# Embedding-bag pooling by one-hot count matmuls, between two dense MLPs

A Trainium2 kernel in raw Bass, and a series of changes to it. Each change is traced through the code, then its result is given.

For each of 26 tables, Pool splits every bag index into a quotient and remainder by ROWS = 98, Vector turns them into one-hot rows in chunks of up to ten pairs, and the tensor engine multiplies the one-hots into counts that Scalar copies to `counts`. The tensor engine then multiplies the counts with the table, which Vector has split into three bf16 parts held in `tab` and `res`, and Vector adds the three sums into `pooled`. Sync loads the tables into two alternating buffers. The dense MLP runs before the table loop and the output MLP after it, partly in buffers the loop also uses. Every engine runs its own program, and counting semaphores such as `onehot_ready`, `group_ready`, `parts_ready`, `slot_done` and `acc_free` order them.

## The reference

~~~python
import numpy as np
import jax
import jax.numpy as jnp
def _softmax(x, axis=-1):
    return jax.nn.softmax(x, axis=axis)
def _gelu(x):
    return jax.nn.gelu(x, approximate=True)
def _silu(x):
    return jax.nn.silu(x)
def _sigmoid(x):
    return jax.nn.sigmoid(x)
def _layernorm(x, axis=-1, eps=1e-05):
    m = jnp.mean(x, axis=axis, keepdims=True)
    v = jnp.var(x, axis=axis, keepdims=True)
    return (x - m) / jnp.sqrt(v + eps)
def _scatter_add(tgt, idx, src, axis=0):
    return tgt.at[idx].add(src)
def _segment_sum(src, seg, n):
    return jax.ops.segment_sum(src, seg, n)
kernel_name = 'mk_rec_standalone_d1_rec_r8_f362c4'
def setup_inputs(seed: int=0):
    np.random.seed(seed)
    _w = jnp.asarray
    def _rec_inputs():
        import jax
        import jax.numpy as jnp
        _rk = jax.random.key(seed)
        r_dense_features = -0.000520686 + 1.00062 * jax.random.normal(jax.random.fold_in(_rk, 1), (512, 512), jnp.float32)
        r_sparse_features = jax.random.randint(jax.random.fold_in(_rk, 2), (26, 512, 50), 0, 12500, jnp.int32)
        return (r_dense_features, r_sparse_features)
    r_dense_features, r_sparse_features = _rec_inputs()
    def _L0_rec_setup():
        import jax, jax.numpy as jnp
        import numpy as np
        NUM_TABLES = 26
        NUM_EMB = 12500
        EMB_DIM = 64
        DENSE_DIM = 512
        BATCH = 512
        BAG = 50
        HIDDEN_OUT = 512
        def _mlp(x, w1, b1, w2, b2):
            h = jax.nn.relu(x @ w1.T + b1)
            return jax.nn.relu(h @ w2.T + b2)
        key = jax.random.key(seed)
        ks = jax.random.split(key, 12)
        dense_features = jax.random.normal(ks[0], (BATCH, DENSE_DIM), dtype=jnp.float32)
        sparse_features = jax.random.randint(ks[1], (NUM_TABLES, BATCH, BAG), 0, NUM_EMB, dtype=jnp.int64)
        emb_tables = jax.random.normal(ks[2], (NUM_TABLES, NUM_EMB, EMB_DIM), dtype=jnp.float32) * 0.01
        d_w1 = jax.random.normal(ks[3], (DENSE_DIM, DENSE_DIM), dtype=jnp.float32) * (1.0 / np.sqrt(DENSE_DIM))
        d_b1 = jnp.zeros((DENSE_DIM,), dtype=jnp.float32)
        d_w2 = jax.random.normal(ks[4], (EMB_DIM, DENSE_DIM), dtype=jnp.float32) * (1.0 / np.sqrt(DENSE_DIM))
        d_b2 = jnp.zeros((EMB_DIM,), dtype=jnp.float32)
        feat_dim = EMB_DIM * NUM_TABLES + EMB_DIM
        o_w1 = jax.random.normal(ks[5], (HIDDEN_OUT, feat_dim), dtype=jnp.float32) * (1.0 / np.sqrt(feat_dim))
        o_b1 = jnp.zeros((HIDDEN_OUT,), dtype=jnp.float32)
        o_w2 = jax.random.normal(ks[6], (1, HIDDEN_OUT), dtype=jnp.float32) * (1.0 / np.sqrt(HIDDEN_OUT))
        o_b2 = jnp.zeros((1,), dtype=jnp.float32)
        return dict(dense_features=dense_features, sparse_features=sparse_features, emb_tables=emb_tables, d_w1=d_w1, d_b1=d_b1, d_w2=d_w2, d_b2=d_b2, o_w1=o_w1, o_b1=o_b1, o_w2=o_w2, o_b2=o_b2)
    _L0_rec_all = _L0_rec_setup()
    _L0_rec_in = {k: v for k, v in _L0_rec_all.items() if k in ('emb_tables', 'd_w1', 'd_b1', 'd_w2', 'd_b2', 'o_w1', 'o_b1', 'o_w2', 'o_b2')}
    del _L0_rec_all
    return {'r_dense_features': r_dense_features, 'r_sparse_features': r_sparse_features, 'L0_rec_emb_tables': _L0_rec_in['emb_tables'], 'L0_rec_d_w1': _L0_rec_in['d_w1'], 'L0_rec_d_b1': _L0_rec_in['d_b1'], 'L0_rec_d_w2': _L0_rec_in['d_w2'], 'L0_rec_d_b2': _L0_rec_in['d_b2'], 'L0_rec_o_w1': _L0_rec_in['o_w1'], 'L0_rec_o_b1': _L0_rec_in['o_b1'], 'L0_rec_o_w2': _L0_rec_in['o_w2'], 'L0_rec_o_b2': _L0_rec_in['o_b2']}
def reference(r_dense_features, r_sparse_features, L0_rec_emb_tables, L0_rec_d_w1, L0_rec_d_b1, L0_rec_d_w2, L0_rec_d_b2, L0_rec_o_w1, L0_rec_o_b1, L0_rec_o_w2, L0_rec_o_b2):
    import jax
    import jax.numpy as jnp
    def _L0_rec_ref(dense_features, sparse_features, emb_tables, d_w1, d_b1, d_w2, d_b2, o_w1, o_b1, o_w2, o_b2):
        import jax, jax.numpy as jnp
        import numpy as np
        NUM_TABLES = 26
        NUM_EMB = 12500
        EMB_DIM = 64
        DENSE_DIM = 512
        BATCH = 512
        BAG = 50
        HIDDEN_OUT = 512
        def _mlp(x, w1, b1, w2, b2):
            h = jax.nn.relu(x @ w1.T + b1)
            return jax.nn.relu(h @ w2.T + b2)
        dense_x = _mlp(dense_features, d_w1, d_b1, d_w2, d_b2)
        pooled = jax.vmap(lambda tbl, idx: jnp.take(tbl, idx, axis=0).sum(axis=1))(emb_tables, sparse_features)
        B = dense_features.shape[0]
        emb_x = jnp.transpose(pooled, (1, 0, 2)).reshape(B, -1)
        features = jnp.concatenate([dense_x, emb_x], axis=1)
        logits = _mlp(features, o_w1, o_b1, o_w2, o_b2)
        return logits
    y = _L0_rec_ref(r_dense_features, r_sparse_features, L0_rec_emb_tables, L0_rec_d_w1, L0_rec_d_b1, L0_rec_d_w2, L0_rec_d_b2, L0_rec_o_w1, L0_rec_o_b1, L0_rec_o_w2, L0_rec_o_b2)
    return y
_drawn_inputs = setup_inputs
def setup_inputs(seed=0):
    import zlib
    import numpy as np
    out = dict(_drawn_inputs(seed))
    spreads = {'L0_rec_d_b1': (0.0, 0.1), 'L0_rec_d_b2': (0.0, 0.1), 'L0_rec_o_b1': (0.0, 0.1)}
    factors = {}
    for name, (base, spread) in spreads.items():
        noise = np.random.default_rng([zlib.crc32(name.encode()), seed]).standard_normal(out[name].shape)
        drawn = base * np.exp(spread * noise) if base else spread * noise
        out[name] = jnp.asarray(drawn.astype(out[name].dtype))
    for name, factor in factors.items():
        out[name] = (out[name] * factor).astype(out[name].dtype)
    return out
~~~

## The kernel

This version passes the check below.

~~~python
from contextlib import ExitStack
import concourse.bass as bass
from concourse import mybir
def embedding_bag_mlp_program(nc, dense_T, bag_index, tables, d_w1T, d_b1, d_w2T, d_b2,
                              o_w1T, o_b1, o_w2T, o_b2, logits):
    fp32, bf16 = mybir.dt.float32, mybir.dt.bfloat16
    ALU = mybir.AluOpType
    ACT = mybir.ActivationFunctionType
    AX = mybir.AxisListType
    P = 128
    T, V, E = tables.shape
    DD, B = dense_T.shape
    HID = o_w1T.shape[1]
    BAG = 50
    ROWS = -(-V // P)
    LAST = V - (P - 1) * ROWS
    HALF = P // 2
    SLOT = P
    NSLOT = B // SLOT
    PAIRS = SLOT // 2
    GROUP = 512 // ROWS
    CHUNK = 2 * GROUP
    GROUPS = [(q, min(GROUP, PAIRS - q)) for q in range(0, PAIRS, GROUP)]
    CHUNKS = [(q, min(CHUNK, PAIRS - q)) for q in range(0, PAIRS, CHUNK)]
    NC, NG = len(CHUNKS), len(GROUPS)
    AHEAD = 3
    PIECES = 7
    PW = ROWS // PIECES * E
    PIECE_AT = {(1, 1): 0, (1, 4): 1, (2, 0): 2, (2, 3): 3, (2, 5): 4, (3, 1): 5, (3, 4): 6}
    MAGIC = 1.5 * 2.0 ** 23
    KD, KH, KF = DD // P, HID // P, T * E // P
    assert ROWS % PIECES == 0 and T % 2 == 0 and NSLOT % 2 == 0 and NSLOT * NC % 2 == 0
    assert NSLOT * NG % 2 == 0 and BAG <= HALF
    ctx = ExitStack()
    with ctx:
        def sb(name, shape, dt):
            return ctx.enter_context(nc.sbuf_tensor(name, shape, dt))
        def pb(name, shape, dt=fp32):
            return ctx.enter_context(nc.psum_tensor(name, shape, dt))
        def sem(name):
            return ctx.enter_context(nc.semaphore(name))
        tab = [sb(f"table{i}", [P, ROWS * E], fp32) for i in range(2)]
        res = [sb(f"residual{i}", [P, ROWS * E], fp32) for i in range(2)]
        counts = [sb(f"counts{i}", [P, SLOT * ROWS], bf16) for i in range(2)]
        oh_hi = [sb(f"onehot_hi{i}", [P, CHUNK, P], bf16) for i in range(4)]
        oh_lo = [sb(f"onehot_lo{i}", [P, CHUNK, ROWS], bf16) for i in range(4)]
        pooled = sb("pooled", [P, NSLOT * T * E], fp32)
        idx = [sb(f"bag_index{i}", [P, B // 2], fp32) for i in range(2)]
        hi2 = [sb(f"hi_twice{i}", [P, B // 2, 2], bf16) for i in range(2)]
        lo2 = [sb(f"lo_twice{i}", [P, B // 2, 2], bf16) for i in range(2)]
        quot, hi_f = (sb(n, [P, B // 2], fp32) for n in ("quotient", "hi_float"))
        inv_rows = sb("inverse_rows", [P, 1], fp32)
        ramp = sb("ramp", [P, P], bf16)
        ident = sb("ident", [P, P], fp32)
        part_sum = [sb(f"part_sum{i}", [P, E], fp32) for i in range(2)]
        dense_x = sb("dense_x", [E, B], fp32)
        b_d1 = sb("bias_d1", [P, KH], fp32)
        b_d2 = sb("bias_d2", [E, 1], fp32)
        b_o1 = sb("bias_o1", [P, KH], fp32)
        b_o2 = sb("bias_o2", [1, 1], fp32)
        w_o2 = sb("weight_o2", [P, KH], fp32)
        out_row = hi_f[0:1, :], quot[0:1, :]
        parts = [x[:, :].bitcast(bf16) for x in tab]
        parts_h = [x.rearrange("p (w h) -> p w h", h=2) for x in parts]
        res_h = [x[:, :].bitcast(bf16).rearrange("p (w h) -> p w h", h=2) for x in res]
        pooled_s = pooled[:, :].rearrange("p (s f) -> p s f", s=NSLOT)
        xT = res[1][:, 0:KD * B].rearrange("p (k n) -> p k n", k=KD)
        w_d1 = res[1][:, KD * B:KD * (B + HID)].rearrange("p (k n) -> p k n", k=KD)
        w_d2 = res[1][:, KD * (B + HID):KD * (B + HID) + KH * E].rearrange("p (k n) -> p k n", k=KH)
        h_d = pooled[:, 0:KH * B].rearrange("p (k n) -> p k n", k=KH)
        KW = (ROWS * E) // HID
        w_a = tab[0][:, 0:KW * HID].rearrange("p (k n) -> p k n", k=KW)
        w_b = res[0][:, 0:(KF - KW) * HID].rearrange("p (k n) -> p k n", k=KF - KW)
        w_dense = res[0][0:E, (KF - KW) * HID:(KF - KW + 1) * HID]
        h_o = res[1][:, 0:KH * B].rearrange("p (k n) -> p k n", k=KH)
        KC = (KF + 1) // 2
        feat = [counts[k // KC][:, :].bitcast(fp32)[:, (k % KC) * B:(k % KC + 1) * B] for k in range(KF)]
        w_feat = [w_a[:, k, :] if k < KW else w_b[:, k - KW, :] for k in range(KF)]
        ps_cnt = [pb(f"ps_counts{i}", [P, 2, 512]) for i in range(2)]
        ps_acc = [pb(f"ps_pooled{i}", [P, 512]) for i in range(2)]
        ps_mlp = [pb(f"ps_mlp{i}", [P, 512]) for i in range(2)]
        constants = sem("constants")
        tails_zero = sem("tails_zero")
        table_loaded = [sem(f"table_loaded{i}") for i in range(2)]
        index_loaded = [sem(f"index_loaded{i}") for i in range(2)]
        index_split = sem("index_split")
        onehot_ready = sem("onehot_ready")
        group_ready = sem("group_ready")
        counts_ready = sem("counts_ready")
        residual_ready = sem("residual_ready")
        parts_ready = sem("parts_ready")
        slot_done = sem("slot_done")
        reduced = sem("reduced")
        acc_free = sem("acc_free")
        dense_loaded = sem("dense_loaded")
        weights_loaded = sem("weights_loaded")
        mlp_ready = sem("mlp_ready")
        mlp_used = sem("mlp_used")
        feat_ready = sem("feat_ready")
        feat_used = [sem(f"feat_used{i}") for i in range(2)]
        out_stored = sem("out_stored")
        GT, CT = NSLOT * NG, NSLOT * NC
        LOADS = 3 * 16
        LOOPS = T // 2 - 1
        def groups_before(s, c):
            return s * NG + min(2 * c, NG)
        block = ctx.enter_context(nc.Block())
        @block.sync
        def _(sp):
            def load_table(t, i):
                for p0, p1 in ((0, 112), (112, P - 1)):
                    sp.dma_start(tab[i][p0:p1, :],
                                 tables[t, p0 * ROWS:p1 * ROWS, :].rearrange("(p r) e -> p (r e)", r=ROWS)
                                 ).then_inc(table_loaded[i], 16)
                sp.dma_start(tab[i][P - 1:P, 0:LAST * E],
                             tables[t, (P - 1) * ROWS:V, :].rearrange("(p r) e -> p (r e)", p=1)
                             ).then_inc(table_loaded[i], 16)
            sp.wait_ge(tails_zero, 2)
            load_table(0, 0)
            with nc.allow_non_contiguous_dma(reason="bias columns, once"):
                for dst, src in ((xT, dense_T.rearrange("(k p) n -> p k n", p=P)),
                                 (w_d1, d_w1T.rearrange("(k p) n -> p k n", p=P)),
                                 (w_d2, d_w2T.rearrange("(k p) n -> p k n", p=P)),
                                 (b_d1[:, :], d_b1.rearrange("(k p) -> p k", p=P)),
                                 (b_d2[:, :], d_b2.rearrange("(p n) -> p n", n=1)),
                                 (b_o1[:, :], o_b1.rearrange("(k p) -> p k", p=P)),
                                 (b_o2[:, :], o_b2.rearrange("(p n) -> p n", n=1)),
                                 (w_o2[:, :], o_w2T.rearrange("(k p) n -> p (k n)", p=P))):
                    sp.dma_start(dst, src).then_inc(dense_loaded, 16)
            load_table(1, 1)
            with sp.Fori(0, LOOPS) as u:
                sp.wait_ge(slot_done, u * (2 * NSLOT) + NSLOT)
                load_table(u * 2 + 2, 0)
                sp.wait_ge(slot_done, u * (2 * NSLOT) + 2 * NSLOT)
                load_table(u * 2 + 3, 1)
            sp.wait_ge(slot_done, (T - 1) * NSLOT)
            for dst, src in ((w_a, o_w1T[E:E + KW * P, :].rearrange("(k p) n -> p k n", p=P)),
                             (w_b, o_w1T[E + KW * P:, :].rearrange("(k p) n -> p k n", p=P)),
                             (w_dense, o_w1T[0:E, :])):
                sp.dma_start(dst, src).then_inc(weights_loaded, 16)
            sp.wait_ge(mlp_used, 2 * KH + 3)
            for h in range(2):
                sp.dma_start(logits[h * (B // 2):(h + 1) * (B // 2), :].rearrange("b n -> n b"), out_row[h]
                             ).then_inc(out_stored, 16)
            sp.wait_ge(out_stored, 32)
        @block.gpsimd
        def _(pool):
            nc.gpsimd.iota(ramp[:, :], pattern=[[1, P]], base=0, channel_multiplier=0,
                           allow_small_or_imprecise_dtypes=True).then_inc(constants, 1)
            nc.gpsimd.memset(ident[:, :], 0.0).then_inc(constants, 1)
            pool.wait_ge(constants, 2)
            nc.gpsimd.affine_select(out=ident[:, :], in_=ident[:, :], compare_op=ALU.not_equal, fill=1.0,
                                    base=0, pattern=[[-1, P]], channel_multiplier=1).then_inc(constants, 1)
            nc.gpsimd.memset(inv_rows[:, :], 1.0 / ROWS)
            pool.drain()
            def load_index(t, i):
                pool.dma_start(idx[i][:, :], bag_index[t, :, :]).then_inc(index_loaded[i], 16)
            def split_index(t, i, turn, load):
                two = [P, B // 2, 2]
                pool.wait_ge(index_loaded[i], turn * 16 + 16)
                nc.gpsimd.tensor_tensor(quot[:, :], idx[i][:, :], inv_rows[:, :].broadcast_to([P, B // 2]), ALU.mult)
                pool.drain()
                nc.gpsimd.tensor_scalar(hi_f[:, :], quot[:, :], -(ROWS - 1) / (2.0 * ROWS), None, ALU.add)
                pool.drain()
                nc.gpsimd.tensor_scalar(quot[:, :], hi_f[:, :], MAGIC, None, ALU.add)
                pool.drain()
                nc.gpsimd.tensor_scalar(hi_f[:, :], quot[:, :], -MAGIC, None, ALU.add)
                pool.drain()
                nc.gpsimd.tensor_scalar(quot[:, :], hi_f[:, :], -float(ROWS), None, ALU.mult)
                pool.drain()
                if not (isinstance(t, int) and t < 2):
                    pool.wait_ge(onehot_ready, t * CT - CT)
                nc.gpsimd.tensor_tensor(lo2[i][:, :, :], idx[i][:, :].unsqueeze(2).broadcast_to(two),
                                        quot[:, :].unsqueeze(2).broadcast_to(two), ALU.add
                                        ).then_inc(index_split, 1)
                nc.gpsimd.tensor_copy(hi2[i][:, :, :], hi_f[:, :].unsqueeze(2).broadcast_to(two)
                                      ).then_inc(index_split, 1)
                pool.drain()
                if load:
                    load_index(t + 2, i)
            load_index(0, 0)
            load_index(1, 1)
            split_index(0, 0, 0, True)
            split_index(1, 1, 0, True)
            with pool.Fori(1, LOOPS) as u:
                split_index(u * 2, 0, u, True)
                split_index(u * 2 + 1, 1, u, True)
            split_index(T - 2, 0, LOOPS, False)
            split_index(T - 1, 1, LOOPS, False)
        @block.vector
        def _(dve):
            def onehots(t, i, n):
                k, c = divmod(n, NC)
                q0, m = CHUNKS[c]
                if n == 0:
                    dve.wait_ge(index_split, t * 2 + 2)
                if n >= 4 or not isinstance(t, int) or t >= 1:
                    dve.wait_ge(group_ready, t * GT + groups_before(*divmod(n - 3, NC)))
                col = k * PAIRS + q0
                for dst, src, w in ((oh_hi[n % 4], hi2[i], P), (oh_lo[n % 4], lo2[i], ROWS)):
                    shape = [P, m, w // 2, 2]
                    last = nc.vector.tensor_tensor(
                        dst[:, 0:m, :].rearrange("p m (w two) -> p m w two", two=2),
                        src[:, col:col + m, :].unsqueeze(2).broadcast_to(shape),
                        ramp[:, 0:w].rearrange("p (w two) -> p w two", two=2).unsqueeze(1).broadcast_to(shape),
                        ALU.is_equal)
                last.then_inc(onehot_ready, 1)
            def residual(t, i, x, turn):
                if x == 0:
                    dve.wait_ge(table_loaded[i], turn * LOADS + LOADS)
                w = slice(x * PW, (x + 1) * PW)
                nc.vector.tensor_tensor(res[i][:, w], tab[i][:, w], parts_h[i][:, w, 1], ALU.subtract
                                        ).then_inc(residual_ready, 1)
            def last_part(t, i, x):
                w = slice(x * PW, (x + 1) * PW)
                dve.wait_ge(residual_ready, t * PIECES + x + 1)
                nc.vector.tensor_tensor(parts_h[i][:, w, 0], res[i][:, w], res_h[i][:, w, 1], ALU.subtract
                                        ).then_inc(parts_ready, 1)
            def pool_slot(t, k):
                s = t * NSLOT + k
                acc = ps_acc[k % 2]
                dve.wait_ge(slot_done, s + 1)
                nc.vector.tensor_reduce(part_sum[k % 2][:, :], acc[:, 0:2 * E].rearrange("p (e h) -> p e h", h=2),
                                        AX.X, ALU.add).then_inc(reduced, 1)
                dve.wait_ge(reduced, s + 1)
                nc.vector.tensor_tensor(pooled_s[:, k, bass.ds(t * E, E)], part_sum[k % 2][:, :], acc[:, 2 * E:3 * E],
                                        ALU.add).then_inc(acc_free, 1)
            def table(t, i, turn_next, last):
                for k in range(NSLOT):
                    for p in range(NC):
                        n = (k + 1) * NC + AHEAD + p
                        x = None if last else PIECE_AT.get((k, p))
                        if x is not None:
                            residual(t + 1, 1 - i, x, turn_next)
                        if n < CT:
                            onehots(t, i, n)
                        elif not last:
                            onehots(t + 1, 1 - i, n - CT)
                        if x is not None:
                            last_part(t + 1, 1 - i, x)
                    pool_slot(t, k)
            nc.vector.memset(part_sum[0][:, :], 0.0).then_inc(acc_free, 2)
            for i in range(2):
                nc.vector.memset(tab[i][96:P, LAST * E:], 0.0).then_inc(tails_zero, 1)
            dve.wait_ge(constants, 1)
            for n in range(NC + AHEAD):
                onehots(0, 0, n)
                if n >= 2 and n < 9:
                    residual(0, 0, n - 2, 0)
                    last_part(0, 0, n - 2)
            dve.wait_ge(mlp_used, KH + 1)
            with dve.Fori(0, LOOPS) as u:
                table(u * 2, 0, u, False)
                table(u * 2 + 1, 1, u + 1, False)
            table(T - 2, 0, LOOPS, False)
            table(T - 1, 1, None, True)
            for k in range(1, KF, 2):
                dve.wait_ge(feat_ready, k + 1)
                nc.vector.tensor_copy(feat[k], ps_mlp[1][:, :]).then_inc(feat_used[1], 1)
        @block.scalar
        def _(act):
            def copy_counts(t, n):
                k, g = divmod(n, NG)
                q0, m = GROUPS[g]
                out = counts[k % 2][:, :].rearrange("p (h x) -> p h x", h=2)
                act.wait_ge(group_ready, t * GT + n + 1)
                nc.scalar.activation(out[:, :, q0 * ROWS:(q0 + m) * ROWS], ps_cnt[n % 2][:, :, 0:m * ROWS],
                                     ACT.Copy).then_inc(counts_ready, 1)
            def relu(dst, ps, bias, n):
                act.wait_ge(mlp_ready, n)
                nc.scalar.activation(dst, ps, ACT.Relu, bias=bias).then_inc(mlp_used, 1)
            def table(t, last):
                for n in range(NG, GT):
                    copy_counts(t, n)
                if not last:
                    for n in range(NG):
                        copy_counts(t + 1, n)
            for n in range(NG):
                copy_counts(0, n)
            act.wait_ge(dense_loaded, 8 * 16)
            for m in range(KH):
                relu(h_d[:, m, :], ps_mlp[m % 2][:, :], b_d1[:, m:m + 1], m + 1)
            relu(dense_x[:, :], ps_mlp[KH % 2][0:E, :], b_d2[:, :], KH + 1)
            with act.Fori(0, LOOPS) as u:
                table(u * 2, False)
                table(u * 2 + 1, False)
            table(T - 2, False)
            table(T - 1, True)
            for k in range(0, KF, 2):
                act.wait_ge(feat_ready, k + 1)
                nc.scalar.activation(feat[k], ps_mlp[0][:, :], ACT.Copy).then_inc(feat_used[0], 1)
            for m in range(KH):
                relu(h_o[:, m, :], ps_mlp[m % 2][:, :], b_o1[:, m:m + 1], KH + 1 + m + 1)
            for h in range(2):
                relu(out_row[h], ps_mlp[KH % 2][0:1, h * (B // 2):(h + 1) * (B // 2)], b_o2[:, :], 2 * KH + 2)
        @block.tensor
        def _(pe):
            def count_group(t, n):
                k, g = divmod(n, NG)
                q0, m = GROUPS[g]
                c = g // 2
                ch = k * NC + c
                pe.wait_ge(onehot_ready, t * CT + ch + 1)
                if n >= 2 or not isinstance(t, int) or t >= 1:
                    pe.wait_ge(counts_ready, t * GT + n - 1)
                for q in range(m):
                    for h in range(2):
                        j = slice(h * HALF, h * HALF + BAG)
                        x = q0 + q - CHUNKS[c][0]
                        last = nc.tensor.matmul(ps_cnt[n % 2][:, h, q * ROWS:(q + 1) * ROWS],
                                                oh_hi[ch % 4][j, x, :], oh_lo[ch % 4][j, x, :],
                                                start=True, stop=True)
                last.then_inc(group_ready, 1)
            def accumulate(t, i, k, l0, l1):
                acc = ps_acc[k % 2]
                cnt = counts[k % 2][:, :].rearrange("p (b l) -> p b l", l=ROWS)
                if l0 == 0:
                    if k == 0:
                        pe.wait_ge(parts_ready, t * PIECES + PIECES)
                    pe.wait_ge(counts_ready, t * GT + (k + 1) * NG)
                    pe.wait_ge(acc_free, t * NSLOT + k + 1)
                for l in range(l0, l1):
                    e = slice(l * E, (l + 1) * E)
                    nc.tensor.matmul(acc[:, 0:2 * E], cnt[:, :, l], parts[i][:, 2 * l * E:2 * (l + 1) * E],
                                     start=(l == 0), stop=(l == ROWS - 1), skip_group_check=True)
                    last = nc.tensor.matmul(acc[:, 2 * E:3 * E], cnt[:, :, l], res_h[i][:, e, 1],
                                            start=False, stop=(l == ROWS - 1), skip_group_check=True)
                if l1 == ROWS:
                    last.then_inc(slot_done, 1)
            def table(t, i, last):
                for k in range(NSLOT):
                    for g in range(NG):
                        n = (k + 1) * NG + g
                        if n < GT:
                            count_group(t, n)
                        elif not last:
                            count_group(t + 1, n - GT)
                        accumulate(t, i, k, g * ROWS // NG, (g + 1) * ROWS // NG)
            def layer(ps, lhs, rhs, n):
                if n >= 3:
                    pe.wait_ge(mlp_used, n - 2)
                for k, (a, b) in enumerate(zip(lhs, rhs)):
                    last = nc.tensor.matmul(ps, a, b, start=(k == 0), stop=(k == len(lhs) - 1))
                last.then_inc(mlp_ready, 1)
            for n in range(NG):
                count_group(0, n)
            pe.wait_ge(dense_loaded, 8 * 16)
            for m in range(KH):
                layer(ps_mlp[m % 2][:, :], [w_d1[:, k, m * P:(m + 1) * P] for k in range(KD)],
                      [xT[:, k, :] for k in range(KD)], m + 1)
            pe.wait_ge(mlp_used, KH)
            layer(ps_mlp[KH % 2][0:E, :], [w_d2[:, k, :] for k in range(KH)],
                  [h_d[:, k, :] for k in range(KH)], KH + 1)
            with pe.Fori(0, LOOPS) as u:
                table(u * 2, 0, False)
                table(u * 2 + 1, 1, False)
            table(T - 2, 0, False)
            table(T - 1, 1, True)
            pe.wait_ge(acc_free, T * NSLOT + 2)
            pe.wait_ge(constants, 3)
            pe.wait_ge(mlp_used, KH + 1)
            for k in range(KF):
                if k >= 2:
                    pe.wait_ge(feat_used[k % 2], k // 2)
                for s in range(NSLOT):
                    last = nc.tensor.transpose(ps_mlp[k % 2][:, s * P:(s + 1) * P],
                                               pooled_s[:, s, k * P:(k + 1) * P], ident[:, :])
                last.then_inc(feat_ready, 1)
            pe.wait_ge(weights_loaded, 3 * 16)
            pe.wait_ge(feat_used[0], (KF + 1) // 2)
            pe.wait_ge(feat_used[1], KF // 2)
            for m in range(KH):
                c = slice(m * P, (m + 1) * P)
                layer(ps_mlp[m % 2][:, :], [w_dense[:, c]] + [w[:, c] for w in w_feat],
                      [dense_x[:, :]] + feat, KH + 1 + m + 1)
            pe.wait_ge(mlp_used, 2 * KH + 1)
            layer(ps_mlp[KH % 2][0:1, :], [w_o2[:, k:k + 1] for k in range(KH)],
                  [h_o[:, k, :] for k in range(KH)], 2 * KH + 2)
def kernel(r_dense_features, r_sparse_features, L0_rec_emb_tables, L0_rec_d_w1, L0_rec_d_b1, L0_rec_d_w2,
           L0_rec_d_b2, L0_rec_o_w1, L0_rec_o_b1, L0_rec_o_w2, L0_rec_o_b2):
    import concourse.bacc as bacc
    import numpy as np
    from concourse.bass_utils import run_bass_kernel_spmd
    a = np.asarray
    sparse = a(r_sparse_features)
    tables, batch, bag = sparse.shape
    by_pair = sparse.reshape(tables, batch // 128, 2, 64, bag).transpose(0, 2, 4, 1, 3)
    by_pair = np.pad(by_pair, ((0, 0), (0, 0), (0, 64 - bag), (0, 0), (0, 0)))
    arrays = {
        "dense_T": a(r_dense_features).T,
        "bag_index": by_pair.reshape(tables, 128, batch // 2),
        "tables": a(L0_rec_emb_tables),
        "d_w1T": a(L0_rec_d_w1).T,
        "d_b1": a(L0_rec_d_b1),
        "d_w2T": a(L0_rec_d_w2).T,
        "d_b2": a(L0_rec_d_b2),
        "o_w1T": a(L0_rec_o_w1).T,
        "o_b1": a(L0_rec_o_b1),
        "o_w2T": a(L0_rec_o_w2).T,
        "o_b2": a(L0_rec_o_b2),
    }
    arrays = {n: np.ascontiguousarray(x) for n, x in arrays.items()}
    nc = bacc.Bacc("TRN2", target_bir_lowering=False, num_devices=1)
    args = [nc.dram_tensor(n, x.shape, mybir.dt.from_np(x.dtype), kind="ExternalInput").ap()
            for n, x in arrays.items()]
    out = nc.dram_tensor("logits", (batch, 1), mybir.dt.float32, kind="ExternalOutput").ap()
    embedding_bag_mlp_program(nc, *args, out)
    r = run_bass_kernel_spmd(nc, [arrays], core_ids=[0])
    return r.results[0]["logits"]
~~~

## The check

Each version is built for the chip and then run in the instruction-level simulator with its race detector on. The run must end, and the outputs must be finite and agree with the reference within bounds. A version can fail by a data race (a PSUM bank conflict among them), a semaphore race, a deadlock, NaN or inf, wrong values, a read of memory that it has not written, or a refusal by the build. The simulator fills memory that was never written with NaN and refuses most reads of bytes that still belong to an earlier tile.

## Change 1, to the kernel above

~~~diff
--- before.py
+++ after.py
@@ -23,7 +23,7 @@
     GROUPS = [(q, min(GROUP, PAIRS - q)) for q in range(0, PAIRS, GROUP)]
     CHUNKS = [(q, min(CHUNK, PAIRS - q)) for q in range(0, PAIRS, CHUNK)]
     NC, NG = len(CHUNKS), len(GROUPS)
-    AHEAD = 3
+    AHEAD = 2
     PIECES = 7
     PW = ROWS // PIECES * E
     PIECE_AT = {(1, 1): 0, (1, 4): 1, (2, 0): 2, (2, 3): 3, (2, 5): 4, (3, 1): 5, (3, 4): 6}
@@ -42,8 +42,8 @@
         tab = [sb(f"table{i}", [P, ROWS * E], fp32) for i in range(2)]
         res = [sb(f"residual{i}", [P, ROWS * E], fp32) for i in range(2)]
         counts = [sb(f"counts{i}", [P, SLOT * ROWS], bf16) for i in range(2)]
-        oh_hi = [sb(f"onehot_hi{i}", [P, CHUNK, P], bf16) for i in range(4)]
-        oh_lo = [sb(f"onehot_lo{i}", [P, CHUNK, ROWS], bf16) for i in range(4)]
+        oh_hi = [sb(f"onehot_hi{i}", [P, CHUNK, P], bf16) for i in range(2)]
+        oh_lo = [sb(f"onehot_lo{i}", [P, CHUNK, ROWS], bf16) for i in range(2)]
         pooled = sb("pooled", [P, NSLOT * T * E], fp32)
         idx = [sb(f"bag_index{i}", [P, B // 2], fp32) for i in range(2)]
         hi2 = [sb(f"hi_twice{i}", [P, B // 2, 2], bf16) for i in range(2)]
@@ -127,12 +127,14 @@
                                  (b_o2[:, :], o_b2.rearrange("(p n) -> p n", n=1)),
                                  (w_o2[:, :], o_w2T.rearrange("(k p) n -> p (k n)", p=P))):
                     sp.dma_start(dst, src).then_inc(dense_loaded, 16)
-            load_table(1, 1)
+            def during(t, i):
+                sp.wait_ge(slot_done, t * NSLOT)
+                load_table(t + 1, 1 - i)
             with sp.Fori(0, LOOPS) as u:
-                sp.wait_ge(slot_done, u * (2 * NSLOT) + NSLOT)
-                load_table(u * 2 + 2, 0)
-                sp.wait_ge(slot_done, u * (2 * NSLOT) + 2 * NSLOT)
-                load_table(u * 2 + 3, 1)
+                during(u * 2, 0)
+                during(u * 2 + 1, 1)
+            sp.wait_ge(slot_done, (T - 2) * NSLOT)
+            load_table(T - 1, 1)
             sp.wait_ge(slot_done, (T - 1) * NSLOT)
             for dst, src in ((w_a, o_w1T[E:E + KW * P, :].rearrange("(k p) n -> p k n", p=P)),
                              (w_b, o_w1T[E + KW * P:, :].rearrange("(k p) n -> p k n", p=P)),
@@ -145,6 +147,8 @@
             sp.wait_ge(out_stored, 32)
         @block.gpsimd
         def _(pool):
+            nc.gpsimd.memset(tab[0][96:P, LAST * E:], 0.0).then_inc(constants, 1)
+            nc.gpsimd.memset(tab[1][96:P, LAST * E:], 0.0).then_inc(constants, 1)
             nc.gpsimd.iota(ramp[:, :], pattern=[[1, P]], base=0, channel_multiplier=0,
                            allow_small_or_imprecise_dtypes=True).then_inc(constants, 1)
             nc.gpsimd.memset(ident[:, :], 0.0).then_inc(constants, 1)
@@ -194,10 +198,10 @@
                 q0, m = CHUNKS[c]
                 if n == 0:
                     dve.wait_ge(index_split, t * 2 + 2)
-                if n >= 4 or not isinstance(t, int) or t >= 1:
-                    dve.wait_ge(group_ready, t * GT + groups_before(*divmod(n - 3, NC)))
+                if n >= 2 or not isinstance(t, int) or t >= 1:
+                    dve.wait_ge(group_ready, t * GT + groups_before(*divmod(n - 1, NC)))
                 col = k * PAIRS + q0
-                for dst, src, w in ((oh_hi[n % 4], hi2[i], P), (oh_lo[n % 4], lo2[i], ROWS)):
+                for dst, src, w in ((oh_hi[n % 2], hi2[i], P), (oh_lo[n % 2], lo2[i], ROWS)):
                     shape = [P, m, w // 2, 2]
                     last = nc.vector.tensor_tensor(
                         dst[:, 0:m, :].rearrange("p m (w two) -> p m w two", two=2),
@@ -245,9 +249,9 @@
             dve.wait_ge(constants, 1)
             for n in range(NC + AHEAD):
                 onehots(0, 0, n)
-                if n >= 2 and n < 9:
-                    residual(0, 0, n - 2, 0)
-                    last_part(0, 0, n - 2)
+                if n >= AHEAD:
+                    residual(0, 0, n - AHEAD, 0)
+                    last_part(0, 0, n - AHEAD)
             dve.wait_ge(mlp_used, KH + 1)
             with dve.Fori(0, LOOPS) as u:
                 table(u * 2, 0, u, False)
@@ -308,7 +312,7 @@
                         j = slice(h * HALF, h * HALF + BAG)
                         x = q0 + q - CHUNKS[c][0]
                         last = nc.tensor.matmul(ps_cnt[n % 2][:, h, q * ROWS:(q + 1) * ROWS],
-                                                oh_hi[ch % 4][j, x, :], oh_lo[ch % 4][j, x, :],
+                                                oh_hi[ch % 2][j, x, :], oh_lo[ch % 2][j, x, :],
                                                 start=True, stop=True)
                 last.then_inc(group_ready, 1)
             def accumulate(t, i, k, l0, l1):
~~~

The change halves the one-hot buffers with AHEAD = 2, moves table loads into `during`, ties the startup pieces to AHEAD, and adds two Pool tail memsets that increment `constants`. Two things are to be checked: whether every wait on `constants` still covers the `ramp` or `ident` write its engine needs, and whether the Pool memsets of `tab` are ordered against the Vector memsets and the `load_table` DMAs.

`constants` now receives five increments: two tail memsets, the iota of `ramp`, the memset of `ident` and the `affine_select`. The waits keep their counts. `dve.wait_ge(constants, 1)` is met by the first tail memset, before `ramp` is written. `pool.wait_ge(constants, 2)` is met by the two tail memsets, and `pe.wait_ge(constants, 3)` by the iota. None of them covers its write.

Both Pool and Vector zero `tab[i][96:P, LAST * E:]`. Pool's memset of `tab[0]` raises `constants`. Ahead of Vector's memset of the same bytes stands only the memset of `part_sum[0]`. Vector's first wait, `dve.wait_ge(constants, 1)`, comes after both of its tail memsets.

So no semaphore joins the two writes of `tab[0]`, and they race. `sp.wait_ge(tails_zero, 2)` counts only Vector's memsets, so a late Pool memset can also wipe table values that `load_table(0, 0)` put in partitions 96 to 126. Pool's short count is a second fault: `affine_select` no longer waits for the memset of `ident`. Vector and the tensor engine still get `ramp` and `ident` in order through `index_split`, which Pool raises after its drain.

Verdict: it fails with a data race.

Result: the version failed with a data race.

~~~text
RaceCondition: Single-core race (core 0)
WRITE(table0) without proper synchronization with prior op WRITE(table0) which is Pool instruction #5, but this WRITE is only synchronized with Pool instructions through #4.
Prior Instruction I-127 :  PL Memset out=[dt.float32@table0_set+605568:[[6272, 32], [1, 2816]]] mode=Const constant=0  update:S[constants]++1
Current Instruction I-269 : DVE Memset out=[dt.float32@table0_set+605568:[[6272, 32], [1, 2816]]] mode=Const constant=0  update:S[tails_zero]++1
~~~

## Change 2, to the kernel above

~~~diff
--- before.py
+++ after.py
@@ -23,7 +23,7 @@
     GROUPS = [(q, min(GROUP, PAIRS - q)) for q in range(0, PAIRS, GROUP)]
     CHUNKS = [(q, min(CHUNK, PAIRS - q)) for q in range(0, PAIRS, CHUNK)]
     NC, NG = len(CHUNKS), len(GROUPS)
-    AHEAD = 3
+    AHEAD = 2
     PIECES = 7
     PW = ROWS // PIECES * E
     PIECE_AT = {(1, 1): 0, (1, 4): 1, (2, 0): 2, (2, 3): 3, (2, 5): 4, (3, 1): 5, (3, 4): 6}
@@ -42,8 +42,8 @@
         tab = [sb(f"table{i}", [P, ROWS * E], fp32) for i in range(2)]
         res = [sb(f"residual{i}", [P, ROWS * E], fp32) for i in range(2)]
         counts = [sb(f"counts{i}", [P, SLOT * ROWS], bf16) for i in range(2)]
-        oh_hi = [sb(f"onehot_hi{i}", [P, CHUNK, P], bf16) for i in range(4)]
-        oh_lo = [sb(f"onehot_lo{i}", [P, CHUNK, ROWS], bf16) for i in range(4)]
+        oh_hi = [sb(f"onehot_hi{i}", [P, CHUNK, P], bf16) for i in range(2)]
+        oh_lo = [sb(f"onehot_lo{i}", [P, CHUNK, ROWS], bf16) for i in range(2)]
         pooled = sb("pooled", [P, NSLOT * T * E], fp32)
         idx = [sb(f"bag_index{i}", [P, B // 2], fp32) for i in range(2)]
         hi2 = [sb(f"hi_twice{i}", [P, B // 2, 2], bf16) for i in range(2)]
@@ -194,10 +194,10 @@
                 q0, m = CHUNKS[c]
                 if n == 0:
                     dve.wait_ge(index_split, t * 2 + 2)
-                if n >= 4 or not isinstance(t, int) or t >= 1:
-                    dve.wait_ge(group_ready, t * GT + groups_before(*divmod(n - 3, NC)))
+                if n >= 2 or not isinstance(t, int) or t >= 1:
+                    dve.wait_ge(group_ready, t * GT + groups_before(*divmod(n - 1, NC)))
                 col = k * PAIRS + q0
-                for dst, src, w in ((oh_hi[n % 4], hi2[i], P), (oh_lo[n % 4], lo2[i], ROWS)):
+                for dst, src, w in ((oh_hi[n % 2], hi2[i], P), (oh_lo[n % 2], lo2[i], ROWS)):
                     shape = [P, m, w // 2, 2]
                     last = nc.vector.tensor_tensor(
                         dst[:, 0:m, :].rearrange("p m (w two) -> p m w two", two=2),
@@ -308,7 +308,7 @@
                         j = slice(h * HALF, h * HALF + BAG)
                         x = q0 + q - CHUNKS[c][0]
                         last = nc.tensor.matmul(ps_cnt[n % 2][:, h, q * ROWS:(q + 1) * ROWS],
-                                                oh_hi[ch % 4][j, x, :], oh_lo[ch % 4][j, x, :],
+                                                oh_hi[ch % 2][j, x, :], oh_lo[ch % 2][j, x, :],
                                                 start=True, stop=True)
                 last.then_inc(group_ready, 1)
             def accumulate(t, i, k, l0, l1):
~~~

The change cuts `oh_hi` and `oh_lo` from four buffers to two, indexes them modulo two, sets AHEAD to 2, and makes `onehots` wait for the groups before chunk n - 1. Two things are to be checked: whether that `group_ready` wait covers the last matmul reading the reused buffer, and whether every `group_ready` value awaited can be reached without the tensor engine waiting on later Vector work.

Chunk n fills `oh_hi[n % 2]` and `oh_lo[n % 2]`, last used by chunk n - 2; CT = 28 is even, so parity carries across tables. `groups_before(*divmod(n - 1, NC))` counts every group through chunk n - 2: 2 for n = 2, 13 for n = 8. For n = 0 of table t the wait is t * 52 - 1, and the one group left out belongs to chunk 27, in the other buffer. `group_ready` rises on a group's last matmul, and the Trainium skill, page "TensorE: Matmul & The Clock Gate", states that matmuls complete in program order. All reads are therefore over.

Startup runs n = 0 to 8 and awaits at most 13 groups, exactly what the tensor engine issues first, from chunks 0 to 6 and without parts. Pieces n - 2 give 0 to 6.

In slot k of a table the last chunk, (k+1) * 7 + 8, awaits (k+2) * 13 groups. The tensor engine issues the last of these within slot k, from chunks already written, and `acc_free` stands at t * 4 + k + 2 against t * 4 + k + 1 awaited. No circle forms.

Verdict: it passes the check.

Result: the version passed the check.

## Change 3, on top of change 2

~~~diff
--- before.py
+++ after.py
@@ -52,7 +52,7 @@
         inv_rows = sb("inverse_rows", [P, 1], fp32)
         ramp = sb("ramp", [P, P], bf16)
         ident = sb("ident", [P, P], fp32)
-        part_sum = [sb(f"part_sum{i}", [P, E], fp32) for i in range(2)]
+        part_sum = sb("part_sum", [P, E], fp32)
         dense_x = sb("dense_x", [E, B], fp32)
         b_d1 = sb("bias_d1", [P, KH], fp32)
         b_d2 = sb("bias_d2", [E, 1], fp32)
@@ -127,12 +127,14 @@
                                  (b_o2[:, :], o_b2.rearrange("(p n) -> p n", n=1)),
                                  (w_o2[:, :], o_w2T.rearrange("(k p) n -> p (k n)", p=P))):
                     sp.dma_start(dst, src).then_inc(dense_loaded, 16)
-            load_table(1, 1)
+            def during(t, i):
+                sp.wait_ge(slot_done, t * NSLOT)
+                load_table(t + 1, 1 - i)
             with sp.Fori(0, LOOPS) as u:
-                sp.wait_ge(slot_done, u * (2 * NSLOT) + NSLOT)
-                load_table(u * 2 + 2, 0)
-                sp.wait_ge(slot_done, u * (2 * NSLOT) + 2 * NSLOT)
-                load_table(u * 2 + 3, 1)
+                during(u * 2, 0)
+                during(u * 2 + 1, 1)
+            sp.wait_ge(slot_done, (T - 2) * NSLOT)
+            load_table(T - 1, 1)
             sp.wait_ge(slot_done, (T - 1) * NSLOT)
             for dst, src in ((w_a, o_w1T[E:E + KW * P, :].rearrange("(k p) n -> p k n", p=P)),
                              (w_b, o_w1T[E + KW * P:, :].rearrange("(k p) n -> p k n", p=P)),
@@ -220,10 +222,10 @@
                 s = t * NSLOT + k
                 acc = ps_acc[k % 2]
                 dve.wait_ge(slot_done, s + 1)
-                nc.vector.tensor_reduce(part_sum[k % 2][:, :], acc[:, 0:2 * E].rearrange("p (e h) -> p e h", h=2),
+                nc.vector.tensor_reduce(part_sum[:, :], acc[:, 0:2 * E].rearrange("p (e h) -> p e h", h=2),
                                         AX.X, ALU.add).then_inc(reduced, 1)
                 dve.wait_ge(reduced, s + 1)
-                nc.vector.tensor_tensor(pooled_s[:, k, bass.ds(t * E, E)], part_sum[k % 2][:, :], acc[:, 2 * E:3 * E],
+                nc.vector.tensor_tensor(pooled_s[:, k, bass.ds(t * E, E)], part_sum[:, :], acc[:, 2 * E:3 * E],
                                         ALU.add).then_inc(acc_free, 1)
             def table(t, i, turn_next, last):
                 for k in range(NSLOT):
@@ -239,15 +241,15 @@
                         if x is not None:
                             last_part(t + 1, 1 - i, x)
                     pool_slot(t, k)
-            nc.vector.memset(part_sum[0][:, :], 0.0).then_inc(acc_free, 2)
+            nc.vector.memset(part_sum[:, :], 0.0).then_inc(acc_free, 2)
             for i in range(2):
                 nc.vector.memset(tab[i][96:P, LAST * E:], 0.0).then_inc(tails_zero, 1)
             dve.wait_ge(constants, 1)
             for n in range(NC + AHEAD):
                 onehots(0, 0, n)
-                if n >= 2 and n < 9:
-                    residual(0, 0, n - 2, 0)
-                    last_part(0, 0, n - 2)
+                if n >= AHEAD:
+                    residual(0, 0, n - AHEAD, 0)
+                    last_part(0, 0, n - AHEAD)
             dve.wait_ge(mlp_used, KH + 1)
             with dve.Fori(0, LOOPS) as u:
                 table(u * 2, 0, u, False)
~~~

The change replaces the two `part_sum` buffers by one, moves table loads into a `during` helper, and writes the startup piece bounds in terms of AHEAD. Two things are to be checked: whether each `load_table` in `during` waits for the last reader of the `tab` buffer it overwrites, and whether the `tensor_reduce` of one slot is ordered after the preceding slot's `tensor_tensor` read of `part_sum`.

`during(t, i)` waits for `slot_done` of t * 4 and fills `tab[1 - i]`, the buffer of table t - 1. That count comes from table t - 1's last matmul, and its matmuls waited for all seven `parts_ready`, so Vector's accesses are over too. Table 25 waits for 96, the end of table 23. The loads are ordered.

In `pool_slot`, `tensor_reduce` writes `part_sum`, and `tensor_tensor` reads it and raises `acc_free`. The next `tensor_reduce` waits only for `slot_done`. The tensor engine starts slot s + 1 on `acc_free` of s + 2; with the initial 2, that is reached when slot s - 1 is pooled, so the read of slot s is not included.

In the last table, at k = 3, n starts at 4 * 7 + 2 = 30, past CT = 28, and `last` is True, so no chunk and no piece stands between slots. Slot 103's `tensor_reduce` directly follows slot 102's `tensor_tensor` and overwrites the one `part_sum` with no wait on that read. Issue order on the Vector queue does not supply it.

Verdict: it fails with a data race.

Result: the version failed with a data race.

~~~text
RaceCondition: Single-core race (core 0)
WRITE(part_sum) without proper synchronization with prior op READ(part_sum) which is DVE instruction #2029, but this WRITE is only synchronized with DVE instructions through #2028.
Prior Instruction I-1001 : DVE TensorTensor wait:S[reduced]>=103 out=[dt.float32@pooled_set+4928:[[6656, 128], [1, 64]]] in=[dt.float32@part_sum_set:[[64, 128], [1, 64]], dt.float32@ps_pooled0_set+128:[[512, 128], [1, 64]]] op=AluOpType.add  update:S[acc_free]++1
Current Instruction I-1003 : DVE TensorReduce wait:S[slot_done]>=104 out=[dt.float32@part_sum_set:[[64, 128], [1, 64]]] in=[dt.float32@ps_pooled1_set:[[512, 128], [2, 64], [1, 2]]] op=AluOpType.add axis=AxisListType.X  update:S[reduced]++1
~~~

## Change 4, to the kernel above

~~~diff
--- before.py
+++ after.py
@@ -127,12 +127,14 @@
                                  (b_o2[:, :], o_b2.rearrange("(p n) -> p n", n=1)),
                                  (w_o2[:, :], o_w2T.rearrange("(k p) n -> p (k n)", p=P))):
                     sp.dma_start(dst, src).then_inc(dense_loaded, 16)
-            load_table(1, 1)
+            def during(t, i):
+                sp.wait_ge(slot_done, t * NSLOT)
+                load_table(t + 1, 1 - i)
             with sp.Fori(0, LOOPS) as u:
-                sp.wait_ge(slot_done, u * (2 * NSLOT) + NSLOT)
-                load_table(u * 2 + 2, 0)
-                sp.wait_ge(slot_done, u * (2 * NSLOT) + 2 * NSLOT)
-                load_table(u * 2 + 3, 1)
+                during(u * 2, 0)
+                during(u * 2 + 1, 1)
+            sp.wait_ge(slot_done, (T - 2) * NSLOT)
+            load_table(T - 1, 1)
             sp.wait_ge(slot_done, (T - 1) * NSLOT)
             for dst, src in ((w_a, o_w1T[E:E + KW * P, :].rearrange("(k p) n -> p k n", p=P)),
                              (w_b, o_w1T[E + KW * P:, :].rearrange("(k p) n -> p k n", p=P)),
~~~

The change drops the early `load_table(1, 1)` and issues each load of table t + 1 from a `during` helper, with the final table loaded after the loop. Two things are to be checked: whether each load's `slot_done` wait covers the last reader of the `tab` buffer it overwrites, and whether every table is loaded exactly once, into the buffer and `table_loaded` turn that `residual` expects.

`during(t, i)` waits for `slot_done` of t * NSLOT and writes `tab[1 - i]`, which table t - 1 used. `slot_done` reaches 4 * t when the last matmul of table t - 1 completes. Its matmuls began after all seven `parts_ready`, so Vector's reads in `residual` and writes in `last_part` on that buffer were finished as well. At t = 0 the wait is for 0; `tab[1]` has then only its tail memset, which `sp.wait_ge(tails_zero, 2)` covers.

`load_table(0, 0)` loads table 0. The loop has LOOPS = 12 trips: `during(u * 2, 0)` loads table 2u + 1 into buffer 1, and `during(u * 2 + 1, 1)` loads table 2u + 2 into buffer 0, giving tables 1 to 24. The closing wait for 24 * 4 = 96 precedes table 25 into buffer 1.

Each buffer thus receives 13 tables of 48 increments, in order. `residual` expects table t in buffer t % 2 at turn t // 2; table 25 has turn 12, which is the LOOPS passed by `table(T - 2, 0, LOOPS, False)`.

Verdict: it passes the check.

Result: the version passed the check.

## Change 5, to the kernel above

~~~diff
--- before.py
+++ after.py
@@ -67,7 +67,7 @@
         xT = res[1][:, 0:KD * B].rearrange("p (k n) -> p k n", k=KD)
         w_d1 = res[1][:, KD * B:KD * (B + HID)].rearrange("p (k n) -> p k n", k=KD)
         w_d2 = res[1][:, KD * (B + HID):KD * (B + HID) + KH * E].rearrange("p (k n) -> p k n", k=KH)
-        h_d = pooled[:, 0:KH * B].rearrange("p (k n) -> p k n", k=KH)
+        h_d = pooled_s[:, 0:KH, 0:B]
         KW = (ROWS * E) // HID
         w_a = tab[0][:, 0:KW * HID].rearrange("p (k n) -> p k n", k=KW)
         w_b = res[0][:, 0:(KF - KW) * HID].rearrange("p (k n) -> p k n", k=KF - KW)
@@ -83,6 +83,7 @@
         tails_zero = sem("tails_zero")
         table_loaded = [sem(f"table_loaded{i}") for i in range(2)]
         index_loaded = [sem(f"index_loaded{i}") for i in range(2)]
+        index_steps = sem("index_steps")
         index_split = sem("index_split")
         onehot_ready = sem("onehot_ready")
         group_ready = sem("group_ready")
~~~

The change makes `h_d` a strided view of `pooled_s`, taking the first B columns of each slot, and declares a semaphore `index_steps` that nothing uses. Two things are to be checked: whether the `h_d` view gives the scalar writes and tensor reads the same KH disjoint blocks inside `pooled`, and whether every `pool_slot` write to those columns follows the dense layer's last read of `h_d`.

`pooled` has 4 * 26 * 64 = 6656 columns, and `pooled_s` cuts them into four slots of 1664. KH = 512 // 128 = 4 equals NSLOT, and B = 512 is below 1664, so `pooled_s[:, 0:KH, 0:B]` names four blocks starting at columns 0, 1664, 3328 and 4992. They do not overlap. Scalar's `relu(h_d[:, m, :], ...)` and the tensor engine's `h_d[:, k, :]` both go through this one view, each as 512 adjacent columns, so every block written is the block read. `pe.wait_ge(mlp_used, KH)` holds the reads until all four are written.

Pooled values land in these columns when t * 64 is below 512, so for tables 0 to 7 in every slot. The second dense layer raises `mlp_ready` to 5 on its last matmul, after reading `h_d`. Scalar's fifth `relu` waits for that and raises `mlp_used` to 5.

Vector stands at `dve.wait_ge(mlp_used, KH + 1)`, also 5, before its first `pool_slot`, so no pooled write precedes those reads. The semaphore `index_steps` has neither a wait nor an increment.

Verdict: it passes the check.

Result: the version passed the check.

## Change 6, to the kernel above

~~~diff
--- before.py
+++ after.py
@@ -245,9 +245,9 @@
             dve.wait_ge(constants, 1)
             for n in range(NC + AHEAD):
                 onehots(0, 0, n)
-                if n >= 2 and n < 9:
-                    residual(0, 0, n - 2, 0)
-                    last_part(0, 0, n - 2)
+                if n >= AHEAD:
+                    residual(0, 0, n - AHEAD, 0)
+                    last_part(0, 0, n - AHEAD)
             dve.wait_ge(mlp_used, KH + 1)
             with dve.Fori(0, LOOPS) as u:
                 table(u * 2, 0, u, False)
~~~

The change starts the first table's `residual` and `last_part` pieces at n = AHEAD, which is 3, instead of n = 2, and drops the upper bound. Two things are to be checked: whether the startup loop still issues exactly pieces 0 to 6, and whether the `onehots` waits between those pieces can all be met before the tensor engine needs `parts_ready`.

The startup loop is `for n in range(NC + AHEAD)` with NC = 7 and AHEAD = 3, so n runs from 0 to 9. The condition `n >= AHEAD` admits n = 3 to 9, seven values, and `n - AHEAD` is 0 to 6. PIECES is 7, so each piece of the first table is issued once, and `parts_ready` reaches the 7 that `accumulate` awaits. Without the upper bound the loop end itself stops the pieces at 6.

The last piece now stands behind `onehots(0, 0, 9)`. From n = 4 on, a chunk waits for `groups_before(*divmod(n - 3, NC))`; for n = 9 that is `groups_before(0, 6)`, or 12. The tensor engine opens with `count_group(0, n)` for 13 groups. They need chunks 0 to 6 and Scalar's copies, but no `parts_ready`.

Groups 0 to 11, which chunk 9 awaits, come from chunks 0 to 5, all written earlier on the Vector queue. So `onehots` passes, piece 6 follows, and the first `accumulate` finds its seven parts.

Verdict: it passes the check.

Result: the version passed the check.

## Change 7, on top of change 4

~~~diff
--- before.py
+++ after.py
@@ -23,7 +23,7 @@
     GROUPS = [(q, min(GROUP, PAIRS - q)) for q in range(0, PAIRS, GROUP)]
     CHUNKS = [(q, min(CHUNK, PAIRS - q)) for q in range(0, PAIRS, CHUNK)]
     NC, NG = len(CHUNKS), len(GROUPS)
-    AHEAD = 3
+    AHEAD = 2
     PIECES = 7
     PW = ROWS // PIECES * E
     PIECE_AT = {(1, 1): 0, (1, 4): 1, (2, 0): 2, (2, 3): 3, (2, 5): 4, (3, 1): 5, (3, 4): 6}
@@ -196,10 +196,10 @@
                 q0, m = CHUNKS[c]
                 if n == 0:
                     dve.wait_ge(index_split, t * 2 + 2)
-                if n >= 4 or not isinstance(t, int) or t >= 1:
-                    dve.wait_ge(group_ready, t * GT + groups_before(*divmod(n - 3, NC)))
+                if n >= 2 or not isinstance(t, int) or t >= 1:
+                    dve.wait_ge(group_ready, t * GT + groups_before(*divmod(n - 1, NC)))
                 col = k * PAIRS + q0
-                for dst, src, w in ((oh_hi[n % 4], hi2[i], P), (oh_lo[n % 4], lo2[i], ROWS)):
+                for dst, src, w in ((oh_hi[n % 2], hi2[i], P), (oh_lo[n % 2], lo2[i], ROWS)):
                     shape = [P, m, w // 2, 2]
                     last = nc.vector.tensor_tensor(
                         dst[:, 0:m, :].rearrange("p m (w two) -> p m w two", two=2),
@@ -247,9 +247,9 @@
             dve.wait_ge(constants, 1)
             for n in range(NC + AHEAD):
                 onehots(0, 0, n)
-                if n >= 2 and n < 9:
-                    residual(0, 0, n - 2, 0)
-                    last_part(0, 0, n - 2)
+                if n >= AHEAD:
+                    residual(0, 0, n - AHEAD, 0)
+                    last_part(0, 0, n - AHEAD)
             dve.wait_ge(mlp_used, KH + 1)
             with dve.Fori(0, LOOPS) as u:
                 table(u * 2, 0, u, False)
@@ -310,7 +310,7 @@
                         j = slice(h * HALF, h * HALF + BAG)
                         x = q0 + q - CHUNKS[c][0]
                         last = nc.tensor.matmul(ps_cnt[n % 2][:, h, q * ROWS:(q + 1) * ROWS],
-                                                oh_hi[ch % 4][j, x, :], oh_lo[ch % 4][j, x, :],
+                                                oh_hi[ch % 2][j, x, :], oh_lo[ch % 2][j, x, :],
                                                 start=True, stop=True)
                 last.then_inc(group_ready, 1)
             def accumulate(t, i, k, l0, l1):
~~~

The change sets AHEAD to 2, uses two of the four allocated one-hot buffers, makes `onehots` wait for the groups before chunk n - 1, and ties the startup pieces to AHEAD. Two things are to be checked: whether that `group_ready` wait covers the last matmul reading the reused buffer, and whether the startup loop issues all seven pieces with every wait reachable before the table loop.

Both `onehots` and `count_group` now index by chunk modulo 2, so only buffers 0 and 1 of the four are touched. Chunk n overwrites what chunk n - 2 used. `groups_before(*divmod(n - 1, NC))` counts the groups of chunks 0 to n - 2: n = 3 gives 4, n = 8 gives 13. At a table's start n = 0 gives t * 52 - 1; the group left out is chunk 27's, and chunk 27 is odd. The increment sits on each group's last matmul, and matmuls complete in program order, so the last reader is covered.

Startup runs n = 0 to 8, and `n >= AHEAD` with AHEAD = 2 issues pieces 0 to 6. The largest wait, 13 groups, equals the tensor engine's opening loop, which needs chunks 0 to 6 and no parts. Piece 0's wait for 48 on `table_loaded[0]` is met by `load_table(0, 0)`, issued before any `during`.

In the table loop, chunk (k+1) * 7 + 8 awaits (k+2) * 13 groups, and the tensor engine issues exactly that many by the end of slot k, from chunks up to (k+1) * 7 + 6. Those are already written, so `slot_done` follows.

Verdict: it passes the check.

Result: the version passed the check.

## Change 8, on top of change 6

~~~diff
--- before.py
+++ after.py
@@ -23,7 +23,7 @@
     GROUPS = [(q, min(GROUP, PAIRS - q)) for q in range(0, PAIRS, GROUP)]
     CHUNKS = [(q, min(CHUNK, PAIRS - q)) for q in range(0, PAIRS, CHUNK)]
     NC, NG = len(CHUNKS), len(GROUPS)
-    AHEAD = 3
+    AHEAD = 2
     PIECES = 7
     PW = ROWS // PIECES * E
     PIECE_AT = {(1, 1): 0, (1, 4): 1, (2, 0): 2, (2, 3): 3, (2, 5): 4, (3, 1): 5, (3, 4): 6}
@@ -194,10 +194,10 @@
                 q0, m = CHUNKS[c]
                 if n == 0:
                     dve.wait_ge(index_split, t * 2 + 2)
-                if n >= 4 or not isinstance(t, int) or t >= 1:
-                    dve.wait_ge(group_ready, t * GT + groups_before(*divmod(n - 3, NC)))
+                if n >= 2 or not isinstance(t, int) or t >= 1:
+                    dve.wait_ge(group_ready, t * GT + groups_before(*divmod(n - 1, NC)))
                 col = k * PAIRS + q0
-                for dst, src, w in ((oh_hi[n % 4], hi2[i], P), (oh_lo[n % 4], lo2[i], ROWS)):
+                for dst, src, w in ((oh_hi[n % 2], hi2[i], P), (oh_lo[n % 2], lo2[i], ROWS)):
                     shape = [P, m, w // 2, 2]
                     last = nc.vector.tensor_tensor(
                         dst[:, 0:m, :].rearrange("p m (w two) -> p m w two", two=2),
@@ -308,7 +308,7 @@
                         j = slice(h * HALF, h * HALF + BAG)
                         x = q0 + q - CHUNKS[c][0]
                         last = nc.tensor.matmul(ps_cnt[n % 2][:, h, q * ROWS:(q + 1) * ROWS],
-                                                oh_hi[ch % 4][j, x, :], oh_lo[ch % 4][j, x, :],
+                                                oh_hi[ch % 2][j, x, :], oh_lo[ch % 2][j, x, :],
                                                 start=True, stop=True)
                 last.then_inc(group_ready, 1)
             def accumulate(t, i, k, l0, l1):
~~~

The change sets AHEAD to 2, makes `onehots` and `count_group` index the one-hot buffers modulo two while four stay allocated, and waits for the groups before chunk n - 1. Two things are to be checked: whether the startup loop still issues pieces 0 to 6 with reachable waits, and whether the `group_ready` wait covers the last matmul reading the `oh_hi` and `oh_lo` buffers being overwritten.

With AHEAD = 2, `range(NC + AHEAD)` gives n = 0 to 8, and `n >= AHEAD` issues pieces 0 to 6, one each. Chunk 8 waits for `groups_before(1, 0)` = 13 groups. The tensor engine's opening loop issues NG = 13 groups from chunks 0 to 6, before any `accumulate` asks for `parts_ready`, so piece 6 behind chunk 8 is reached.

`onehots` and `count_group` agree on chunk modulo 2, and buffers 2 and 3 stay idle. Chunk n replaces chunk n - 2, and the wait counts all groups through chunk n - 2: 2 for n = 2, 12 for n = 7. CT = 28 keeps parity between tables; at n = 0 the wait of t * 52 - 1 omits only chunk 27's group, which reads the other buffer. The group's last matmul raises `group_ready`, and matmuls complete in program order.

Inside slot k, Vector's last chunk, (k+1) * 7 + 8, awaits (k+2) * 13 groups. The tensor engine has issued all of them by the end of slot k, using chunks up to (k+1) * 7 + 6 that Vector wrote earlier, so neither engine waits on the other's later work.

Verdict: it passes the check.

Result: the version passed the check.
